# One-hot construction for the picked tables: work split between the scalar and vector engines, with the semaphores that go with it

A Trainium2 kernel in raw Bass, reviewed for correctness before it was run.

## The reference

~~~python
import numpy as np
import jax
import jax.numpy as jnp
def _softmax(x, axis=-1):
    return jax.nn.softmax(x, axis=axis)
def _gelu(x):
    return jax.nn.gelu(x, approximate=True)
def _silu(x):
    return jax.nn.silu(x)
def _sigmoid(x):
    return jax.nn.sigmoid(x)
def _layernorm(x, axis=-1, eps=1e-05):
    m = jnp.mean(x, axis=axis, keepdims=True)
    v = jnp.var(x, axis=axis, keepdims=True)
    return (x - m) / jnp.sqrt(v + eps)
def _scatter_add(tgt, idx, src, axis=0):
    return tgt.at[idx].add(src)
def _segment_sum(src, seg, n):
    return jax.ops.segment_sum(src, seg, n)
kernel_name = 'mk_dlrm_tower_d1_rec_r8_c52220'
def setup_inputs(seed: int=0):
    np.random.seed(seed)
    _w = jnp.asarray
    def _rec_inputs():
        import jax
        import jax.numpy as jnp
        _tk = jax.random.key(seed)
        ids = jnp.stack([jax.random.randint(jax.random.fold_in(_tk, 200 + f), (512,), 0, v, jnp.int32) for f, v in enumerate([1000, 1000, 1250, 125000, 12500, 12500, 1000, 1000, 12500, 12500, 12500, 12500, 12500, 1250, 12500, 1250, 12500, 1250, 1000, 1000, 1000, 1000, 1000, 1000, 1000, 1000])], axis=1)
        tbl_0 = 0.05 * jax.random.normal(jax.random.fold_in(_tk, 500 + 0), (1000, 128), jnp.float32)
        tbl_1 = 0.05 * jax.random.normal(jax.random.fold_in(_tk, 500 + 1), (1000, 128), jnp.float32)
        tbl_2 = 0.05 * jax.random.normal(jax.random.fold_in(_tk, 500 + 2), (1250, 128), jnp.float32)
        tbl_3 = 0.05 * jax.random.normal(jax.random.fold_in(_tk, 500 + 3), (125000, 128), jnp.float32)
        tbl_4 = 0.05 * jax.random.normal(jax.random.fold_in(_tk, 500 + 4), (12500, 128), jnp.float32)
        tbl_5 = 0.05 * jax.random.normal(jax.random.fold_in(_tk, 500 + 5), (12500, 128), jnp.float32)
        tbl_6 = 0.05 * jax.random.normal(jax.random.fold_in(_tk, 500 + 6), (1000, 128), jnp.float32)
        tbl_7 = 0.05 * jax.random.normal(jax.random.fold_in(_tk, 500 + 7), (1000, 128), jnp.float32)
        tbl_8 = 0.05 * jax.random.normal(jax.random.fold_in(_tk, 500 + 8), (12500, 128), jnp.float32)
        tbl_9 = 0.05 * jax.random.normal(jax.random.fold_in(_tk, 500 + 9), (12500, 128), jnp.float32)
        tbl_10 = 0.05 * jax.random.normal(jax.random.fold_in(_tk, 500 + 10), (12500, 128), jnp.float32)
        tbl_11 = 0.05 * jax.random.normal(jax.random.fold_in(_tk, 500 + 11), (12500, 128), jnp.float32)
        tbl_12 = 0.05 * jax.random.normal(jax.random.fold_in(_tk, 500 + 12), (12500, 128), jnp.float32)
        tbl_13 = 0.05 * jax.random.normal(jax.random.fold_in(_tk, 500 + 13), (1250, 128), jnp.float32)
        tbl_14 = 0.05 * jax.random.normal(jax.random.fold_in(_tk, 500 + 14), (12500, 128), jnp.float32)
        tbl_15 = 0.05 * jax.random.normal(jax.random.fold_in(_tk, 500 + 15), (1250, 128), jnp.float32)
        tbl_16 = 0.05 * jax.random.normal(jax.random.fold_in(_tk, 500 + 16), (12500, 128), jnp.float32)
        tbl_17 = 0.05 * jax.random.normal(jax.random.fold_in(_tk, 500 + 17), (1250, 128), jnp.float32)
        tbl_18 = 0.05 * jax.random.normal(jax.random.fold_in(_tk, 500 + 18), (1000, 128), jnp.float32)
        tbl_19 = 0.05 * jax.random.normal(jax.random.fold_in(_tk, 500 + 19), (1000, 128), jnp.float32)
        tbl_20 = 0.05 * jax.random.normal(jax.random.fold_in(_tk, 500 + 20), (1000, 128), jnp.float32)
        tbl_21 = 0.05 * jax.random.normal(jax.random.fold_in(_tk, 500 + 21), (1000, 128), jnp.float32)
        tbl_22 = 0.05 * jax.random.normal(jax.random.fold_in(_tk, 500 + 22), (1000, 128), jnp.float32)
        tbl_23 = 0.05 * jax.random.normal(jax.random.fold_in(_tk, 500 + 23), (1000, 128), jnp.float32)
        tbl_24 = 0.05 * jax.random.normal(jax.random.fold_in(_tk, 500 + 24), (1000, 128), jnp.float32)
        tbl_25 = 0.05 * jax.random.normal(jax.random.fold_in(_tk, 500 + 25), (1000, 128), jnp.float32)
        _rk = jax.random.fold_in(_tk, 7)
        r_dense_proj = -0.000520686 + 1.00062 * jax.random.normal(jax.random.fold_in(_rk, 101), (512, 128), jnp.float32)
        W_top1 = 0.0405887 * jax.random.normal(jax.random.fold_in(_tk, 801), (607, 512), jnp.float32)
        W_top2 = 0.0441942 * jax.random.normal(jax.random.fold_in(_tk, 802), (512, 256), jnp.float32)
        W_top3 = 0.0625 * jax.random.normal(jax.random.fold_in(_tk, 803), (256, 1), jnp.float32)
        b_top1 = jnp.zeros((512,), jnp.float32)
        b_top2 = jnp.zeros((256,), jnp.float32)
        return (r_dense_proj, ids, tbl_0, tbl_1, tbl_2, tbl_3, tbl_4, tbl_5, tbl_6, tbl_7, tbl_8, tbl_9, tbl_10, tbl_11, tbl_12, tbl_13, tbl_14, tbl_15, tbl_16, tbl_17, tbl_18, tbl_19, tbl_20, tbl_21, tbl_22, tbl_23, tbl_24, tbl_25, W_top1, b_top1, W_top2, b_top2, W_top3)
    r_dense_proj, ids, tbl_0, tbl_1, tbl_2, tbl_3, tbl_4, tbl_5, tbl_6, tbl_7, tbl_8, tbl_9, tbl_10, tbl_11, tbl_12, tbl_13, tbl_14, tbl_15, tbl_16, tbl_17, tbl_18, tbl_19, tbl_20, tbl_21, tbl_22, tbl_23, tbl_24, tbl_25, W_top1, b_top1, W_top2, b_top2, W_top3 = _rec_inputs()
    def _L0_rec_setup():
        import jax, jax.numpy as jnp
        import numpy as np
        key = jax.random.key(seed)
        k1, k2 = jax.random.split(key)
        B, N_SPARSE, D = (2048, 26, 128)
        dense_proj = jax.random.normal(k1, (B, D), dtype=jnp.float32)
        sparse_embs = jax.random.normal(k2, (B, N_SPARSE, D), dtype=jnp.float32)
        return {'dense_proj': dense_proj, 'sparse_embs': sparse_embs}
    _L0_rec_all = _L0_rec_setup()
    _L0_rec_in = {k: v for k, v in _L0_rec_all.items() if k in ()}
    del _L0_rec_all
    return {'r_dense_proj': r_dense_proj, 'ids': ids, 'tbl_0': tbl_0, 'tbl_1': tbl_1, 'tbl_2': tbl_2, 'tbl_3': tbl_3, 'tbl_4': tbl_4, 'tbl_5': tbl_5, 'tbl_6': tbl_6, 'tbl_7': tbl_7, 'tbl_8': tbl_8, 'tbl_9': tbl_9, 'tbl_10': tbl_10, 'tbl_11': tbl_11, 'tbl_12': tbl_12, 'tbl_13': tbl_13, 'tbl_14': tbl_14, 'tbl_15': tbl_15, 'tbl_16': tbl_16, 'tbl_17': tbl_17, 'tbl_18': tbl_18, 'tbl_19': tbl_19, 'tbl_20': tbl_20, 'tbl_21': tbl_21, 'tbl_22': tbl_22, 'tbl_23': tbl_23, 'tbl_24': tbl_24, 'tbl_25': tbl_25, 'W_top1': W_top1, 'b_top1': b_top1, 'W_top2': W_top2, 'b_top2': b_top2, 'W_top3': W_top3}
def reference(r_dense_proj, ids, tbl_0, tbl_1, tbl_2, tbl_3, tbl_4, tbl_5, tbl_6, tbl_7, tbl_8, tbl_9, tbl_10, tbl_11, tbl_12, tbl_13, tbl_14, tbl_15, tbl_16, tbl_17, tbl_18, tbl_19, tbl_20, tbl_21, tbl_22, tbl_23, tbl_24, tbl_25, W_top1, b_top1, W_top2, b_top2, W_top3):
    import jax
    import jax.numpy as jnp
    def _L0_rec_ref(dense_proj, sparse_embs):
        import jax, jax.numpy as jnp
        import numpy as np
        all_vecs = jnp.concatenate([dense_proj[:, None, :], sparse_embs], axis=1)
        n = all_vecs.shape[1]
        interactions = jnp.einsum('bnd,bmd->bnm', all_vecs, all_vecs)
        rows, cols = np.triu_indices(n, k=1)
        interact_flat = interactions[:, rows, cols]
        return jnp.concatenate([dense_proj, interact_flat], axis=1)
    e = jnp.stack([tbl_0[ids[:, 0]], tbl_1[ids[:, 1]], tbl_2[ids[:, 2]], tbl_3[ids[:, 3]], tbl_4[ids[:, 4]], tbl_5[ids[:, 5]], tbl_6[ids[:, 6]], tbl_7[ids[:, 7]], tbl_8[ids[:, 8]], tbl_9[ids[:, 9]], tbl_10[ids[:, 10]], tbl_11[ids[:, 11]], tbl_12[ids[:, 12]], tbl_13[ids[:, 13]], tbl_14[ids[:, 14]], tbl_15[ids[:, 15]], tbl_16[ids[:, 16]], tbl_17[ids[:, 17]], tbl_18[ids[:, 18]], tbl_19[ids[:, 19]], tbl_20[ids[:, 20]], tbl_21[ids[:, 21]], tbl_22[ids[:, 22]], tbl_23[ids[:, 23]], tbl_24[ids[:, 24]], tbl_25[ids[:, 25]]], axis=1)
    z = _L0_rec_ref(r_dense_proj, e)
    z = z.reshape(z.shape[0], -1)
    h = jnp.concatenate([z, r_dense_proj], axis=1)
    h = jnp.maximum(h @ W_top1 + b_top1, 0.0)
    h = jnp.maximum(h @ W_top2 + b_top2, 0.0)
    y = h @ W_top3
    return y
_drawn_inputs = setup_inputs
def setup_inputs(seed=0):
    import zlib
    import numpy as np
    out = dict(_drawn_inputs(seed))
    spreads = {'b_top1': (0.0, 0.1), 'b_top2': (0.0, 0.1)}
    factors = {}
    for name, (base, spread) in spreads.items():
        noise = np.random.default_rng([zlib.crc32(name.encode()), seed]).standard_normal(out[name].shape)
        drawn = base * np.exp(spread * noise) if base else spread * noise
        out[name] = jnp.asarray(drawn.astype(out[name].dtype))
    for name, factor in factors.items():
        out[name] = (out[name] * factor).astype(out[name].dtype)
    return out
~~~

## The kernel before

This version passed the check below.

~~~python
import concourse.bass as bass
from concourse import mybir
from contextlib import ExitStack
BATCH = 512
DIM = 128
TABLES = 26
VECS = TABLES + 1
TILE = 128
TILES = BATCH // TILE
HALF = TILE // 2
Y_TILES = [(0, 2), (2, 3), (3, 4)]
HID1 = 512
HID2 = 256
S1 = HID1 // 128
S2 = HID2 // 128
QUADS = 4
PER_QUAD = HALF // QUADS
CHUNKS = 4
LAYERS = [[(27, 23), (10, 7)],
          [(27, 0), (14, 11)],
          [(27, 4), (19, 15), (4, 0)],
          [(27, 8), (22, 19), (7, 3)]]
PICK_TABLES = [7, 18, 19, 20, 21, 22, 23, 24, 25]
GATHER_TABLES = [f for f in range(TABLES) if f not in PICK_TABLES]
PICKED = len(PICK_TABLES)
GATHERED = len(GATHER_TABLES)
PICK_ROWS = 1000
PER_PART = 8
PICK_PARTS = PICK_ROWS // PER_PART
PIECE = PER_PART // 2
PARTS_A = 112
GROUPS = [(f, min(4, GATHERED - f)) for f in range(0, GATHERED, 4)]
NG = len(GROUPS)
WARM_UPS = 12
TURNS_AFTER = {1: [(0, 0)], 2: [(0, 1)], 3: [(0, 2)], 4: [(0, 3), (0, 4)], 5: [(1, 0)], 6: [(1, 1)], 8: [(1, 2)]}
def build_dlrm(nc, a, y_out):
    fp32 = mybir.dt.float32
    fp32r = mybir.dt.float32r
    fp16 = mybir.dt.float16
    bf16 = mybir.dt.bfloat16
    i32 = mybir.dt.int32
    ALU = mybir.AluOpType
    ACT = mybir.ActivationFunctionType
    ctx = ExitStack()
    with ctx:
        def sb(name, shape, dt=fp32):
            return ctx.enter_context(nc.sbuf_tensor(name, shape, dt))
        def bank(name):
            return ctx.enter_context(nc.psum_tensor(name, [128, 512], fp32))
        def sem(name):
            return ctx.enter_context(nc.semaphore(name))
        ids = sb("ids", [128, TILES, GATHERED], i32)
        rows = [sb(f"rows{i}", [128, GATHERED, DIM]) for i in range(2)]
        vecs = sb("vecs", [128, BATCH, VECS])
        dense = sb("dense", [128, BATCH])
        pairs = sb("pairs", [128, CHUNKS, BATCH])
        w1 = sb("w1", [128, CHUNKS, HID1])
        w1_dense = sb("w1_dense", [128, HID1])
        w1_dense_both = sb("w1_dense_both", [128, 2, HID1])
        w2 = sb("w2", [128, S1, HID2])
        w3 = sb("w3", [128, S2])
        b1 = sb("b1", [128, S1])
        b2 = sb("b2", [128, S2])
        identity = sb("identity", [128, 128])
        h1 = [sb(f"h1_{i}", [128, S1, TILE]) for i in range(2)]
        h2 = sb("h2", [128, S2, BATCH])
        y = sb("y", [1, BATCH])
        minus_first = sb("minus_first", [PICK_PARTS, 1])
        pick_ids = [sb(f"pick_ids{i}", [128, BATCH], i32) for i in range(2)]
        offset = [sb(f"offset{i}", [PICK_PARTS, BATCH], fp16) for i in range(2)]
        table = [sb(f"table{i}", [PICK_PARTS, PER_PART, DIM]) for i in range(2)]
        table_hi = [sb(f"table_hi{i}", [PICK_PARTS, PER_PART, DIM], fp32r) for i in range(2)]
        table_lo = [sb(f"table_lo{i}", [PICK_PARTS, PER_PART, DIM], fp32r) for i in range(2)]
        distance = sb("distance", [PICK_PARTS, BATCH], fp16)
        act_probe = sb("act_probe", [1, 2])
        blank = sb("blank", [128, 512], bf16)
        one = sb("one", [PICK_PARTS, 1])
        minus_last = sb("minus_last", [PICK_PARTS, 1])
        onehot = [sb(f"onehot{i}", [PICK_PARTS, PIECE, BATCH], fp32r) for i in range(2)]
        turned = [bank(f"turned{i}") for i in range(2)]
        gram = [bank(f"gram{i}") for i in range(2)]
        shared = [bank(f"shared{i}") for i in range(2)]
        h2_sum = [bank(f"h2_sum{i}") for i in range(S2)]
        y_sum = turned[0][0:1, :]
        ids_in = sem("ids_in")
        minus_first_in = sem("minus_first_in")
        dense_in = sem("dense_in")
        w1_in = sem("w1_in")
        w1_dense_in = sem("w1_dense_in")
        w2_in = sem("w2_in")
        small_in = sem("small_in")
        pick_ids_in = [sem(f"pick_ids_in{i}") for i in range(2)]
        table_in = [sem(f"table_in{i}") for i in range(2)]
        rows_in = [[sem(f"rows_in{i}_{g}") for g in range(NG)] for i in range(2)]
        identity_zero = sem("identity_zero")
        identity_ready = sem("identity_ready")
        pairs_zero = sem("pairs_zero")
        w1_dense_ready = sem("w1_dense_ready")
        dense_placed = sem("dense_placed")
        table_hi_ready = sem("table_hi_ready")
        table_lo_ready = sem("table_lo_ready")
        offset_ready = sem("offset_ready")
        onehot_ready = sem("onehot_ready")
        distance_ready = sem("distance_ready")
        last_onehot_ready = sem("last_onehot_ready")
        act_constants_ready = sem("act_constants_ready")
        blank_zero = sem("blank_zero")
        onehot_used = sem("onehot_used")
        picked_placed = sem("picked_placed")
        turned_ready = sem("turned_ready")
        turned_placed = sem("turned_placed")
        gram_ready = sem("gram_ready")
        layer_act = sem("layer_act")
        layer_dve = sem("layer_dve")
        pairs_act = sem("pairs_act")
        pairs_dve = sem("pairs_dve")
        h1_sum_ready = sem("h1_sum_ready")
        h1_ready = sem("h1_ready")
        h2_sum_ready = sem("h2_sum_ready")
        h2_ready = sem("h2_ready")
        y_sum_ready = sem("y_sum_ready")
        y_ready = sem("y_ready")
        y_stored = sem("y_stored")
        block = ctx.enter_context(nc.Block())
        def load_pick_ids(eng, u):
            if u >= 2:
                eng.wait_ge(offset_ready, u - 1)
            eng.dma_start(pick_ids[u % 2][:, :], a["pick_ids"][u:u + 1, :].to_broadcast([128, BATCH])
                          ).then_inc(pick_ids_in[u % 2], 16)
        def load_table(eng, u):
            if u >= 2:
                eng.wait_ge(table_hi_ready, u - 1)
                eng.wait_ge(table_lo_ready, u - 1)
            of = a[f"tbl_{PICK_TABLES[u]}"].rearrange("(p r) d -> p r d", r=PER_PART)
            to = table[u % 2]
            eng.dma_start(to[0:PARTS_A, :, :], of[0:PARTS_A]).then_inc(table_in[u % 2], 16)
            eng.dma_start(to[PARTS_A:PICK_PARTS, :, :], of[PARTS_A:PICK_PARTS]).then_inc(table_in[u % 2], 16)
        @block.sync
        def _(sp):
            sp.dma_start(ids[:, :, :], a["ids"]).then_inc(ids_in, 16)
            load_table(sp, 0)
            load_pick_ids(sp, 1)
            load_table(sp, 1)
            sp.dma_start(dense[:, :], a["dense_t"]).then_inc(dense_in, 16)
            for u in range(2, PICKED):
                load_pick_ids(sp, u)
                load_table(sp, u)
            sp.dma_start(w1_dense_both[:, :, :], a["w1_dense"]).then_inc(w1_dense_in, 16)
            sp.dma_start(w1[:, :, :], a["w1_pairs"]).then_inc(w1_in, 16)
            sp.dma_start(b1[:, :], a["b1"]).then_inc(small_in, 16)
            sp.dma_start(b2[:, :], a["b2"]).then_inc(small_in, 16)
            sp.dma_start(w3[:, :], a["w3"]).then_inc(small_in, 16)
            sp.dma_start(w2[:, :, :], a["w2"]).then_inc(w2_in, 16)
            sp.wait_ge(y_ready, len(Y_TILES))
            sp.dma_start(y_out, y[:, :]).then_inc(y_stored, 16)
            sp.wait_ge(y_stored, 16)
        @block.gpsimd
        def _(pool):
            nc.gpsimd.memset(identity[:, :], 0.0).then_inc(identity_zero, 1)
            pool.wait_ge(identity_zero, 1)
            nc.gpsimd.affine_select(out=identity[:, :], in_=identity[:, :], compare_op=ALU.not_equal,
                                    fill=1.0, base=0, pattern=[[-1, 128]],
                                    channel_multiplier=1).then_inc(identity_ready, 1)
            pool.wait_ge(ids_in, 16)
            for t in range(TILES):
                for g, (f0, n) in enumerate(GROUPS):
                    if t >= 2:
                        pool.wait_ge(turned_ready, NG * (t - 2) + g + 1)
                    for f in range(f0, f0 + n):
                        pool.indirect_dma_start(
                            rows[t % 2][:, f, :], None, a[f"tbl_{GATHER_TABLES[f]}"],
                            bass.IndirectOffsetOnAxis(ids[:, t, f:f + 1], 0)).then_inc(rows_in[t % 2][g], 16)
        @block.tensor
        def _(pe):
            def keep_warm(count, free_bank):
                for _ in range(count):
                    nc.tensor.matmul(free_bank[:, :], blank[:, 0:128], blank[:, :], start=True, stop=True)
            def pick(u):
                if u >= 2:
                    pe.wait_ge(picked_placed, u - 1)
                for c0, part in [(0, 0), (0, 1), (PIECE, 0), (PIECE, 1)]:
                    if c0 == 0:
                        pe.wait_ge((table_hi_ready, table_lo_ready)[part], u + 1)
                    for c in range(c0, c0 + PIECE):
                        if part == 0 and c < PER_PART - 1:
                            pe.wait_ge(onehot_ready, (PER_PART - 1) * u + c + 1)
                        elif part == 0:
                            pe.wait_ge(last_onehot_ready, u + 1)
                        last = nc.tensor.matmul(shared[u % 2][:, :], (table_hi, table_lo)[part][u % 2][:, c, :],
                                                onehot[c0 // PIECE][:, c - c0, :],
                                                start=c == 0 and part == 0, stop=c == PER_PART - 1 and part == 1)
                    if part == 1:
                        last.then_inc(onehot_used, 1)
            def turn(t, g):
                k = t * NG + g
                f0, n = GROUPS[g]
                pe.wait_ge(rows_in[t % 2][g], 16 * n * (t // 2 + 1))
                if k >= 2:
                    pe.wait_ge(turned_placed, k - 1)
                for u in range(n):
                    last = nc.tensor.transpose(turned[k % 2][:, u * 128:(u + 1) * 128],
                                               rows[t % 2][:, f0 + u, :], identity[:, :])
                last.then_inc(turned_ready, 1)
            def products(t, half):
                if half == 0:
                    pe.wait_ge(turned_placed, NG * (t + 1))
                if t == 0 and half == 0:
                    pe.wait_ge(dense_placed, 1)
                    pe.wait_ge(picked_placed, PICKED)
                if t >= 1:
                    pe.wait_ge(pairs_act, 2 * t + half - 1)
                    pe.wait_ge(pairs_dve, 2 * t + half - 1)
                for i in range(PER_QUAD):
                    for j in range(QUADS):
                        x = vecs[:, t * TILE + half * HALF + PER_QUAD * j + i, :]
                        last = nc.tensor.matmul(gram[half][32 * j:32 * j + VECS, i * VECS:(i + 1) * VECS],
                                                x, x, start=True, stop=True)
                last.then_inc(gram_ready, 1)
            def layer1(t, slices=range(S1)):
                cols = slice(t * TILE, (t + 1) * TILE)
                if t == 0:
                    pe.wait_ge(dense_in, 16)
                    pe.wait_ge(w1_in, 16)
                    pe.wait_ge(w1_dense_ready, 1)
                for s in slices:
                    if S1 * t + s >= 2:
                        pe.wait_ge(h1_ready, S1 * t + s - 1)
                    o = slice(s * 128, (s + 1) * 128)
                    out = shared[s % 2][:, 0:TILE]
                    nc.tensor.matmul(out, w1_dense[:, o], dense[:, cols], start=True, stop=False)
                    if s == 0:
                        pe.wait_ge(pairs_act, 2 * (t + 1))
                        pe.wait_ge(pairs_dve, 2 * (t + 1))
                    for c in range(CHUNKS):
                        last = nc.tensor.matmul(out, w1[:, c, o], pairs[:, c, cols],
                                                start=False, stop=c == CHUNKS - 1)
                    last.then_inc(h1_sum_ready, 1)
            def layer2(t):
                if t == 0:
                    pe.wait_ge(w2_in, 16)
                else:
                    pe.wait_ge(h2_ready, S2 * t)
                for o in range(S2):
                    for s in range(S1):
                        if o == 0:
                            pe.wait_ge(h1_ready, S1 * t + s + 1)
                        last = nc.tensor.matmul(h2_sum[o][:, 0:TILE], w2[:, s, o * 128:(o + 1) * 128],
                                                h1[t % 2][:, s, :], start=s == 0, stop=s == S1 - 1)
                    last.then_inc(h2_sum_ready, 1)
            def layer3(k):
                t0, t1 = Y_TILES[k]
                if k == 0:
                    pe.wait_ge(small_in, 48)
                else:
                    pe.wait_ge(y_ready, k)
                cols = slice(t0 * TILE, t1 * TILE)
                for o in range(S2):
                    pe.wait_ge(h2_ready, S2 * (t1 - 1) + o + 1)
                    last = nc.tensor.matmul(y_sum[:, cols], w3[:, o:o + 1], h2[:, o, cols],
                                            start=o == 0, stop=o == S2 - 1)
                last.then_inc(y_sum_ready, 1)
            pe.wait_ge(blank_zero, 1)
            keep_warm(WARM_UPS, h2_sum[1])
            for u in range(PICKED):
                pick(u)
                if u == 0:
                    pe.wait_ge(identity_ready, 1)
                for t, g in TURNS_AFTER.get(u, []):
                    turn(t, g)
            products(0, 0)
            turn(1, 3)
            products(0, 1)
            turn(1, 4)
            keep_warm(2, h2_sum[1])
            products(1, 0)
            turn(2, 0)
            keep_warm(2, h2_sum[1])
            layer1(0, [0])
            products(1, 1)
            layer1(0, [1])
            turn(2, 1)
            layer1(0, [2])
            turn(2, 2)
            layer1(0, [3])
            turn(2, 3)
            layer1(1, [0])
            turn(2, 4)
            layer1(1, [1])
            products(2, 0)
            layer2(0)
            products(2, 1)
            layer1(1, [2, 3])
            turn(3, 0)
            turn(3, 1)
            layer1(2, [0, 1])
            turn(3, 2)
            layer2(1)
            turn(3, 3)
            turn(3, 4)
            layer1(2, [2])
            pe.wait_ge(h2_ready, 2 * S2)
            keep_warm(1, h2_sum[1])
            products(3, 0)
            layer1(2, [3])
            products(3, 1)
            layer2(2)
            pe.wait_ge(turned_placed, NG * TILES)
            layer3(0)
            keep_warm(1, turned[1])
            layer1(3)
            layer3(1)
            layer2(3)
            layer3(2)
        def place_pairs(eng, copy, h, js, layer_sem):
            def put(layer, q):
                rows_n, first = LAYERS[q][layer]
                for j in js:
                    src = gram[h % 2][32 * j:32 * j + rows_n, 0:PER_QUAD * VECS]
                    b0 = h * HALF + PER_QUAD * j
                    last = copy(pairs[32 * q:32 * q + rows_n, :, b0:b0 + PER_QUAD],
                                src.rearrange("n (i m) -> n m i", m=VECS)[:, first:first + CHUNKS, :])
                return last
            for q in range(QUADS):
                last = put(0, q)
            last.then_inc(layer_sem, 1)
            eng.wait_ge(layer_sem, 2 * h + 1)
            put(1, 2)
            put(1, 3).then_inc(layer_sem, 1)
            put(1, 0)
            put(1, 1)
            eng.wait_ge(layer_sem, 2 * h + 2)
            put(2, 2)
            return put(2, 3)
        @block.scalar
        def _(act):
            def place_turned(t, g):
                k = t * NG + g
                f0, n = GROUPS[g]
                act.wait_ge(turned_ready, k + 1)
                nc.scalar.copy(vecs[:, t * TILE:(t + 1) * TILE, 1 + f0:1 + f0 + n].rearrange("d b n -> d n b"),
                               turned[k % 2][:, 0:n * 128].rearrange("d (n b) -> d n b", n=n)
                               ).then_inc(turned_placed, 1)
            def find_offset(u):
                act.wait_ge(pick_ids_in[u % 2], 16 * (u // 2 + 1))
                if u >= 2:
                    act.wait_ge(onehot_ready, (PER_PART - 1) * (u - 1))
                    act.wait_ge(distance_ready, u - 1)
                nc.scalar.activation(offset[u % 2][:, :], pick_ids[u % 2][0:PICK_PARTS, :], ACT.Identity,
                                     bias=minus_first[:, 0:1]).then_inc(offset_ready, 1)
            def find_distance(u):
                act.wait_ge(offset_ready, u + 1)
                if u >= 1:
                    act.wait_ge(last_onehot_ready, u)
                nc.scalar.activation(distance[:, :], offset[u % 2][:, :], ACT.Abs, bias=minus_last[:, 0:1]
                                     ).then_inc(distance_ready, 1)
            def last_chunk(u):
                if u >= 1:
                    act.wait_ge(onehot_used, 2 * u)
                act.wait_ge(distance_ready, u + 1)
                nc.scalar.activation(onehot[1][:, PIECE - 1, :], distance[:, :], ACT.Relu, bias=one[:, 0:1], scale=-1.0
                                     ).then_inc(last_onehot_ready, 1)
            def split_table(u):
                act.wait_ge(table_in[u % 2], 32 * (u // 2 + 1))
                if u >= 2:
                    act.wait_ge(onehot_used, 2 * (u - 1))
                nc.scalar.copy(table_hi[u % 2][:, :, :], table[u % 2][:, :, :]).then_inc(table_hi_ready, 1)
            def place_picked(u):
                act.wait_ge(onehot_used, 2 * (u + 1))
                nc.scalar.copy(vecs[:, :, 1 + GATHERED + u], shared[u % 2][:, :]).then_inc(picked_placed, 1)
            def act_pairs(h):
                act.wait_ge(gram_ready, h + 1)
                place_pairs(act, nc.scalar.copy, h, (0, 2), layer_act).then_inc(pairs_act, 1)
            def relu1(t, slices=range(S1)):
                if t >= 2:
                    act.wait_ge(h2_sum_ready, S2 * (t - 1))
                for s in slices:
                    act.wait_ge(h1_sum_ready, S1 * t + s + 1)
                    nc.scalar.activation(h1[t % 2][:, s, :], shared[s % 2][:, 0:TILE],
                                         ACT.Relu, bias=b1[:, s:s + 1]).then_inc(h1_ready, 1)
            load_pick_ids(act, 0)
            act.dma_start(minus_first[:, :], a["minus_first"]).then_inc(minus_first_in, 16)
            act.wait_ge(act_constants_ready, 3)
            nc.scalar.activation(act_probe[:, 1:2], act_probe[:, 0:1], ACT.Relu)
            split_table(0)
            find_distance(0)
            last_chunk(0)
            act.wait_ge(minus_first_in, 16)
            find_offset(1)
            split_table(1)
            find_distance(1)
            find_offset(2)
            act.wait_ge(dense_in, 16)
            nc.scalar.copy(vecs[:, :, 0], dense[:, :]).then_inc(dense_placed, 1)
            for u in range(PICKED):
                if u + 1 < PICKED:
                    last_chunk(u + 1)
                if u + 2 < PICKED:
                    split_table(u + 2)
                place_picked(u)
                if u + 3 < PICKED:
                    find_offset(u + 3)
                if u + 2 < PICKED:
                    find_distance(u + 2)
                for t, g in TURNS_AFTER.get(u, []):
                    place_turned(t, g)
            act.wait_ge(pairs_zero, 1)
            act_pairs(0)
            place_turned(1, 3)
            place_turned(1, 4)
            act_pairs(1)
            place_turned(2, 0)
            act.wait_ge(small_in, 48)
            act_pairs(2)
            relu1(0, [0])
            act_pairs(3)
            relu1(0, [1])
            place_turned(2, 1)
            relu1(0, [2])
            place_turned(2, 2)
            relu1(0, [3])
            place_turned(2, 3)
            relu1(1, [0])
            place_turned(2, 4)
            relu1(1, [1])
            act_pairs(4)
            act_pairs(5)
            relu1(1, [2, 3])
            place_turned(3, 0)
            place_turned(3, 1)
            relu1(2, [0, 1])
            place_turned(3, 2)
            place_turned(3, 3)
            place_turned(3, 4)
            relu1(2, [2])
            act_pairs(6)
            relu1(2, [3])
            act_pairs(7)
            relu1(3)
        @block.vector
        def _(dve):
            def relu2(t):
                for o in range(S2):
                    dve.wait_ge(h2_sum_ready, S2 * t + o + 1)
                    nc.vector.tensor_scalar(h2[:, o, t * TILE:(t + 1) * TILE], h2_sum[o][:, 0:TILE],
                                            b2[:, o:o + 1], 0.0, ALU.add, ALU.max).then_inc(h2_ready, 1)
            def place_y(k):
                dve.wait_ge(y_sum_ready, k + 1)
                cols = slice(Y_TILES[k][0] * TILE, Y_TILES[k][1] * TILE)
                nc.vector.tensor_copy(y[:, cols], y_sum[:, cols]).then_inc(y_ready, 1)
            def dve_pairs(h):
                dve.wait_ge(gram_ready, h + 1)
                place_pairs(dve, nc.vector.tensor_copy, h, (1, 3), layer_dve).then_inc(pairs_dve, 1)
            def make_low(u):
                dve.wait_ge(table_hi_ready, u + 1)
                if u >= 2:
                    dve.wait_ge(onehot_used, 2 * (u - 1))
                nc.vector.tensor_tensor(table_lo[u % 2][:, :, :], table[u % 2][:, :, :],
                                        table_hi[u % 2][:, :, :].bitcast(fp32), ALU.subtract
                                        ).then_inc(table_lo_ready, 1)
            def compare(u, half):
                if u >= 1:
                    dve.wait_ge(onehot_used, 2 * (u - 1) + half + 1)
                for k in range(PIECE - half):
                    nc.vector.tensor_scalar(onehot[half][:, k, :], offset[u % 2][:, :], float(half * PIECE + k),
                                            None, ALU.is_equal).then_inc(onehot_ready, 1)
            nc.vector.memset(blank[:, :], 0.0).then_inc(blank_zero, 1)
            nc.vector.memset(act_probe[:, :], 0.0).then_inc(act_constants_ready, 1)
            nc.vector.memset(one[:, :], 1.0).then_inc(act_constants_ready, 1)
            nc.vector.memset(minus_last[:, :], 1.0 - PER_PART).then_inc(act_constants_ready, 1)
            nc.vector.memset(pairs[:, :, :], 0.0).then_inc(pairs_zero, 1)
            dve.wait_ge(pick_ids_in[0], 16)
            dve.wait_ge(minus_first_in, 16)
            nc.vector.tensor_scalar(offset[0][:, :], pick_ids[0][0:PICK_PARTS, :], minus_first[:, 0:1], None,
                                    ALU.add).then_inc(offset_ready, 1)
            dve.wait_ge(offset_ready, 1)
            compare(0, 0)
            make_low(0)
            compare(0, 1)
            for u in range(1, PICKED):
                make_low(u)
                dve.wait_ge(offset_ready, u + 1)
                compare(u, 0)
                compare(u, 1)
            dve.wait_ge(w1_dense_in, 16)
            nc.vector.tensor_tensor(w1_dense[:, :], w1_dense_both[:, 0, :], w1_dense_both[:, 1, :],
                                    ALU.add).then_inc(w1_dense_ready, 1)
            dve.wait_ge(pairs_zero, 1)
            for h in range(5):
                dve_pairs(h)
            dve.wait_ge(small_in, 48)
            relu2(0)
            dve_pairs(5)
            relu2(1)
            dve_pairs(6)
            dve_pairs(7)
            relu2(2)
            place_y(0)
            place_y(1)
            relu2(3)
            place_y(2)
def kernel(**inputs):
    import numpy as _np
    import concourse.bacc as _bacc
    from concourse import mybir as _mybir
    from concourse.bass_utils import run_bass_kernel_spmd as _run
    x = {k: _np.asarray(v) for k, v in inputs.items()}
    W1 = x["W_top1"]
    number = [0] + [1 + f for f in GATHER_TABLES + PICK_TABLES]
    row_of = {}
    for n in range(VECS):
        for m in range(n + 1, VECS):
            row_of[n, m] = DIM + len(row_of)
    n_pairs = len(row_of)
    w1_pairs = _np.zeros((128, CHUNKS, HID1), W1.dtype)
    for q in range(QUADS):
        for c in range(CHUNKS):
            for n in range(VECS):
                m = [first for rows_n, first in LAYERS[q] if n < rows_n][-1] + c
                k = row_of.pop(tuple(sorted((number[n], number[m]))), None)
                if k is not None:
                    w1_pairs[32 * q + n, c] = W1[k]
    assert not row_of
    ids = x["ids"]
    arrays = {
        "ids": ids[:, GATHER_TABLES].reshape(TILES, 128, GATHERED).transpose(1, 0, 2),
        "pick_ids": ids[:, PICK_TABLES].T,
        "minus_first": -PER_PART * _np.arange(PICK_PARTS, dtype=_np.float32)[:, None],
        "dense_t": x["r_dense_proj"].T,
        "w1_dense": _np.stack([W1[:DIM], W1[DIM + n_pairs:]], axis=1),
        "w1_pairs": w1_pairs,
        "w2": x["W_top2"].reshape(S1, 128, HID2).transpose(1, 0, 2),
        "w3": x["W_top3"].reshape(S2, 128).T,
        "b1": x["b_top1"].reshape(S1, 128).T,
        "b2": x["b_top2"].reshape(S2, 128).T,
    }
    for f in range(TABLES):
        arrays[f"tbl_{f}"] = x[f"tbl_{f}"]
    nc = _bacc.Bacc("TRN2", target_bir_lowering=False, num_devices=1)
    arrays = {k: _np.ascontiguousarray(v) for k, v in arrays.items()}
    aps = {k: nc.dram_tensor(f"in_{k}", v.shape, _mybir.dt.from_np(v.dtype), kind="ExternalInput").ap()
           for k, v in arrays.items()}
    y_out = nc.dram_tensor("out_y", (BATCH, 1), _mybir.dt.float32, kind="ExternalOutput").ap()
    build_dlrm(nc, aps, y_out.rearrange("b o -> o b"))
    r = _run(nc, [{f"in_{k}": v for k, v in arrays.items()}], core_ids=[0])
    return r.results[0]["out_y"]
~~~

## The change

The kernel looks up nine small tables by multiplying split table rows with one-hot matrices. Before, the vector engine built seven of the eight one-hot chunks per table, and the scalar engine built the eighth through an Abs and a Relu activation. This version builds all eight with `is_equal` on the vector engine. It drops the `distance` buffer, two constants and three semaphores, and leaves the scalar engine less work in each pick.

~~~diff
--- before.py
+++ after.py
@@ -70,13 +70,10 @@
         offset = [sb(f"offset{i}", [PICK_PARTS, BATCH], fp16) for i in range(2)]
         table = [sb(f"table{i}", [PICK_PARTS, PER_PART, DIM]) for i in range(2)]
         table_hi = [sb(f"table_hi{i}", [PICK_PARTS, PER_PART, DIM], fp32r) for i in range(2)]
         table_lo = [sb(f"table_lo{i}", [PICK_PARTS, PER_PART, DIM], fp32r) for i in range(2)]
-        distance = sb("distance", [PICK_PARTS, BATCH], fp16)
         act_probe = sb("act_probe", [1, 2])
         blank = sb("blank", [128, 512], bf16)
-        one = sb("one", [PICK_PARTS, 1])
-        minus_last = sb("minus_last", [PICK_PARTS, 1])
         onehot = [sb(f"onehot{i}", [PICK_PARTS, PIECE, BATCH], fp32r) for i in range(2)]
         turned = [bank(f"turned{i}") for i in range(2)]
         gram = [bank(f"gram{i}") for i in range(2)]
         shared = [bank(f"shared{i}") for i in range(2)]
@@ -100,11 +97,9 @@
         table_hi_ready = sem("table_hi_ready")
         table_lo_ready = sem("table_lo_ready")
         offset_ready = sem("offset_ready")
         onehot_ready = sem("onehot_ready")
-        distance_ready = sem("distance_ready")
-        last_onehot_ready = sem("last_onehot_ready")
-        act_constants_ready = sem("act_constants_ready")
+        act_probe_zero = sem("act_probe_zero")
         blank_zero = sem("blank_zero")
         onehot_used = sem("onehot_used")
         picked_placed = sem("picked_placed")
         turned_ready = sem("turned_ready")
@@ -181,12 +176,10 @@
                 for c0, part in [(0, 0), (0, 1), (PIECE, 0), (PIECE, 1)]:
                     if c0 == 0:
                         pe.wait_ge((table_hi_ready, table_lo_ready)[part], u + 1)
                     for c in range(c0, c0 + PIECE):
-                        if part == 0 and c < PER_PART - 1:
-                            pe.wait_ge(onehot_ready, (PER_PART - 1) * u + c + 1)
-                        elif part == 0:
-                            pe.wait_ge(last_onehot_ready, u + 1)
+                        if part == 0:
+                            pe.wait_ge(onehot_ready, PER_PART * u + c + 1)
                         last = nc.tensor.matmul(shared[u % 2][:, :], (table_hi, table_lo)[part][u % 2][:, c, :],
                                                 onehot[c0 // PIECE][:, c - c0, :],
                                                 start=c == 0 and part == 0, stop=c == PER_PART - 1 and part == 1)
                     if part == 1:
@@ -342,24 +335,11 @@
                                ).then_inc(turned_placed, 1)
             def find_offset(u):
                 act.wait_ge(pick_ids_in[u % 2], 16 * (u // 2 + 1))
                 if u >= 2:
-                    act.wait_ge(onehot_ready, (PER_PART - 1) * (u - 1))
-                    act.wait_ge(distance_ready, u - 1)
+                    act.wait_ge(onehot_ready, PER_PART * (u - 1))
                 nc.scalar.activation(offset[u % 2][:, :], pick_ids[u % 2][0:PICK_PARTS, :], ACT.Identity,
                                      bias=minus_first[:, 0:1]).then_inc(offset_ready, 1)
-            def find_distance(u):
-                act.wait_ge(offset_ready, u + 1)
-                if u >= 1:
-                    act.wait_ge(last_onehot_ready, u)
-                nc.scalar.activation(distance[:, :], offset[u % 2][:, :], ACT.Abs, bias=minus_last[:, 0:1]
-                                     ).then_inc(distance_ready, 1)
-            def last_chunk(u):
-                if u >= 1:
-                    act.wait_ge(onehot_used, 2 * u)
-                act.wait_ge(distance_ready, u + 1)
-                nc.scalar.activation(onehot[1][:, PIECE - 1, :], distance[:, :], ACT.Relu, bias=one[:, 0:1], scale=-1.0
-                                     ).then_inc(last_onehot_ready, 1)
             def split_table(u):
                 act.wait_ge(table_in[u % 2], 32 * (u // 2 + 1))
                 if u >= 2:
                     act.wait_ge(onehot_used, 2 * (u - 1))
@@ -378,30 +358,24 @@
                     nc.scalar.activation(h1[t % 2][:, s, :], shared[s % 2][:, 0:TILE],
                                          ACT.Relu, bias=b1[:, s:s + 1]).then_inc(h1_ready, 1)
             load_pick_ids(act, 0)
             act.dma_start(minus_first[:, :], a["minus_first"]).then_inc(minus_first_in, 16)
-            act.wait_ge(act_constants_ready, 3)
+            act.wait_ge(act_probe_zero, 1)
             nc.scalar.activation(act_probe[:, 1:2], act_probe[:, 0:1], ACT.Relu)
             split_table(0)
-            find_distance(0)
-            last_chunk(0)
             act.wait_ge(minus_first_in, 16)
+            act.wait_ge(offset_ready, 1)
             find_offset(1)
             split_table(1)
-            find_distance(1)
             find_offset(2)
             act.wait_ge(dense_in, 16)
             nc.scalar.copy(vecs[:, :, 0], dense[:, :]).then_inc(dense_placed, 1)
             for u in range(PICKED):
-                if u + 1 < PICKED:
-                    last_chunk(u + 1)
                 if u + 2 < PICKED:
                     split_table(u + 2)
                 place_picked(u)
                 if u + 3 < PICKED:
                     find_offset(u + 3)
-                if u + 2 < PICKED:
-                    find_distance(u + 2)
                 for t, g in TURNS_AFTER.get(u, []):
                     place_turned(t, g)
             act.wait_ge(pairs_zero, 1)
             act_pairs(0)
@@ -459,15 +433,13 @@
                                         ).then_inc(table_lo_ready, 1)
             def compare(u, half):
                 if u >= 1:
                     dve.wait_ge(onehot_used, 2 * (u - 1) + half + 1)
-                for k in range(PIECE - half):
+                for k in range(PIECE):
                     nc.vector.tensor_scalar(onehot[half][:, k, :], offset[u % 2][:, :], float(half * PIECE + k),
                                             None, ALU.is_equal).then_inc(onehot_ready, 1)
             nc.vector.memset(blank[:, :], 0.0).then_inc(blank_zero, 1)
-            nc.vector.memset(act_probe[:, :], 0.0).then_inc(act_constants_ready, 1)
-            nc.vector.memset(one[:, :], 1.0).then_inc(act_constants_ready, 1)
-            nc.vector.memset(minus_last[:, :], 1.0 - PER_PART).then_inc(act_constants_ready, 1)
+            nc.vector.memset(act_probe[:, :], 0.0).then_inc(act_probe_zero, 1)
             nc.vector.memset(pairs[:, :, :], 0.0).then_inc(pairs_zero, 1)
             dve.wait_ge(pick_ids_in[0], 16)
             dve.wait_ge(minus_first_in, 16)
             nc.vector.tensor_scalar(offset[0][:, :], pick_ids[0][0:PICK_PARTS, :], minus_first[:, 0:1], None,
~~~

## The check

The check is the build for the chip, then a run in the instruction-level simulator with its race detector on. The run must end, and the outputs must be finite and agree with the reference within bounds. The ways it can end:

A. it passes
B. a data race: two accesses to the same memory (SBUF, PSUM or DRAM) that nothing orders, a PSUM bank conflict among them
C. a semaphore race: a wait that different increments can meet, or an increment or clear that is not ordered with a wait and can change what the wait sees
D. deadlock or hang: instructions wait on each other for ever, whether the build finds the cycle, the simulator stops, or the run times out
E. NaN or inf turns up in an output or on the way
F. wrong values: finite, but they differ from the reference by more than the check allows
G. a read of memory that was never written or still holds another tile's data, or an access out of bounds
H. the build refuses the kernel: no space, an operand or instruction that the hardware rules do not allow, or a check of the builder such as low-precision accumulation
I. the chip stops the program with an error

## The review, before the run

The edit concerns `onehot`, `offset` and `act_probe`, the semaphores `onehot_ready` and `offset_ready`, and the edges that the removed semaphores used to carry.

**Counts on `onehot_ready`.** `compare(u, half)` now loops `for k in range(PIECE)`, so each table adds 4 + 4 = 8, all from the vector engine in program order. Chunk c of table u brings the count to 8u + c + 1, and PE waits on `PER_PART * u + c + 1`. The last wait is 72, and 9 × 8 = 72. The `part == 1` matmuls reread chunks already awaited in `part == 0`. Nothing still expects 7 per table.

**Reuse of `onehot`.** `compare(u, half)` waits for `onehot_used >= 2*(u-1)+half+1`. PE increments once after the low part of each half, so this value means pick(u-1) has finished that half. Chunk 7, `onehot[1][:, 3, :]`, now falls under the same wait as its three neighbours. The scalar engine no longer writes the buffer.

**Reuse of `offset`.** `find_offset(u)` overwrites the slot of u-2. It waits on `onehot_ready >= PER_PART * (u - 1)`, which covers all eight compares of table u-2. The other former reader, `find_distance`, is gone, so dropping the `distance_ready` wait loses nothing.

**`offset_ready`, the place that deserves the least trust.** It has two incrementing engines: vector for table 0, scalar for tables 1 to 8. Formerly `find_distance(0)` made the scalar engine wait for the first increment. Without a replacement, `find_offset(1)` could supply count 1 and release the vector engine or SP too early. The new `act.wait_ge(offset_ready, 1)` stands before `find_offset(1)`, so the order is kept. The total is 1 + 8 = 9, which matches the vector wait of u + 1 = 9 for u = 8. `load_pick_ids(u)` waits for u - 1, so the conversion of u-2 has finished.

**Progress at the start.** The scalar engine waits for `act_probe_zero`, table 0, `minus_first` and offset 0. The vector engine produces offset 0 from two DMAs that the scalar engine has already issued. `find_offset(2)` needs `onehot_ready` 8. That needs `make_low(0)`, hence `table_hi_ready` 1, which `split_table(0)` gave earlier. `load_pick_ids(2)` needs only `offset_ready` 1.

**Progress in the loop.** In trip u, `find_offset(u+3)` needs the compares of u+1. Those need offset u+1, made in trip u-2 or the prologue. They also need `table_hi` u+1, made in trip u-1 or the prologue, and pick(u), which `place_picked(u)` has already awaited. No placement of a later turn is needed.

PE's turns after pick(u) wait on placements at least two groups back. For example, k = 4 needs `turned_placed` 3, given in trip 3. `split_table(u+2)` needs table u+2, whose load waits for `table_hi` and `table_lo` of table u. No cycle appears.

**Transitive edges lost.** `last_onehot_ready` also told PE how far the scalar engine had come. Every PE dependency on that engine has its own wait: `table_hi_ready`, `picked_placed`, `turned_placed`, `dense_placed`, `pairs_act`, `h1_ready`. The scalar engine's old `onehot_used >= 2*u` wait in `last_chunk` is repeated in `split_table` and `place_picked`.

**`act_probe`.** The memset increments `act_probe_zero` and the scalar engine waits for 1, so the probe reads initialised memory and its write follows the memset.

**Numerics.** Offsets are integers between -992 and 999, exact in fp16. `is_equal` against 7.0 gives the same 0 or 1 as relu(1 - |x - 7|). The fp32r output form is the one the other chunks already used in the passing version.

**Other checks.** PSUM banks and matmul start/stop flags are unchanged. SBUF and semaphore use shrink. No reference to a removed name (`distance`, `one`, `minus_last`, `last_chunk`, `find_distance`, `act_constants_ready`) remains. The vector engine gets more work per table, which affects time only.

Chances: A 95%, B 1%, C 1%, D 1%, E 0.3%, F 0.7%, G 0.3%, H 0.5%, I 0.2%.

Forecast: A

## The result

The version passed the check. It also gave the right result on a Trainium2 chip.

## An earlier try

An earlier version of this change failed with a semaphore race:

~~~text
SemaphoreRace: Activation (I-1424) increments semaphore 128:offset_ready from 1 to 2 and is not ordered after SP (I-60)'s wait for it >= 1, which can be met by DVE (I-1758) (incremented it to 1) and also by this update: on hardware the wait may pass after either.
~~~

From that version to this one:

~~~diff
--- before.py
+++ after.py
@@ -363,6 +363,7 @@
             nc.scalar.activation(act_probe[:, 1:2], act_probe[:, 0:1], ACT.Relu)
             split_table(0)
             act.wait_ge(minus_first_in, 16)
+            act.wait_ge(offset_ready, 1)
             find_offset(1)
             split_table(1)
             find_offset(2)
~~~

## Why

The riskiest place is `offset_ready`, because two engines increment it. The vector engine gives the first count after it writes `offset[0]`. The scalar engine gives the other eight through `find_offset(1)` to `find_offset(8)`.

Two waits for count 1 depend on that first increment. SP's `load_pick_ids` for table 2 runs `eng.wait_ge(offset_ready, u - 1)` and then overwrites `pick_ids[0]`. The vector engine runs `dve.wait_ge(offset_ready, 1)` and then compares against `offset[0]`.

In the version before, `find_distance(0)` held `act.wait_ge(offset_ready, u + 1)`, which is a wait for 1, ahead of `find_offset(1)`. The change removed that function, and with it a wait that had a second use.

The earlier try decides this point. It differs from the passing version by one line, `act.wait_ge(offset_ready, 1)`. Without it, the scalar engine's waits up to `find_offset(1)` were for the probe memset, table 0, `minus_first` and its own ids, and none of these follows the vector engine's first increment; the `onehot_ready` wait applies only when `u >= 2`. The checker reported that SP's wait for 1 could be met by the vector engine's increment or by the scalar engine's.

If the scalar engine's came first, SP could reload `pick_ids[0]` before the vector engine had read it. The same reasoning reaches the vector engine's own wait, though the message names only SP's.

The added line does not make the scalar engine wait for SP. It orders the two increments, so any count of 1 or more proves that the vector engine's increment has happened. The passing run accepted that.

The later increments come from one engine in code order. The total is 1 + 8 = 9, which equals the vector engine's last wait, `u + 1` at u = 8.

The second place is the change from seven to eight on `onehot_ready`. `compare` now does `for k in range(PIECE)` for both halves, so each table gives 8. PE waits on `PER_PART * u + c + 1`, whose last value is 72 = 9 × 8.

Had PE kept a factor of 7, its last wait would have been 64, and it could have read chunks not yet written. Had `find_offset` kept `(PER_PART - 1) * (u - 1)`, then for u = 2 it would have waited for 7, and `offset[0]` could have been overwritten while the eighth compare still read it. No run of either slip is shown.

The third place is the reuse of `onehot[1][:, 3, :]`, now written by the vector engine. It falls under `dve.wait_ge(onehot_used, 2 * (u - 1) + half + 1)`. For half 1 this is 2u, which PE reaches only after the low-part matmuls of the previous table's second half.

`distance_ready` guarded a buffer and a reader that are gone. `last_onehot_ready` guarded the reuse of that buffer too, and told PE that chunk 7 was written, which the eighth count of `onehot_ready` now does. The scalar engine's other waits on `onehot_used` remain in `split_table` and `place_picked`.

The numbers hold because the offsets lie between -992 and 999, whole numbers that fp16 holds exactly. `is_equal` against 7.0 gives the same 0 or 1 as the old relu(1 - |x - 7|).

The evidence does not settle whether the earlier try would have given wrong values on a chip, nor whether other waits would have been reported after the first. It also shows no times, so it does not tell whether moving the eighth chunk to the vector engine gained anything.

## On a chip

The chip run returned the right result, but one correct run does not exercise every timing of the engines, so the ordering argument rests on the code and the race detector. The Trainium skill's page "VectorE: DVE Perf Modes" says that a vector instruction which reads what the one before it wrote, with no semaphore between them, can read stale data on trn2; the code's `dve.wait_ge(offset_ready, 1)` closes that for `offset[0]`, provided the count comes from the vector engine's own write. Nothing shown says whether the version without the added scalar wait would misbehave on a chip.

## The review in hindsight

The review was right, and the step that decided it was its paragraph on `offset_ready`. It counted two incrementing engines and saw that "Formerly `find_distance(0)` made the scalar engine wait for the first increment." It then found the replacement line in front of `find_offset(1)`. It also stated the danger without the line: `find_offset(1)` "could supply count 1 and release the vector engine or SP too early". The checker stopped the earlier try for that possibility, with SP's wait for 1 named.

Under "Transitive edges lost" it also asked what the removed waits on `last_onehot_ready` and `onehot_used` had ordered beyond their own buffers, and did not stop at checking that the removed names were unused. The counts of 8 per table, 72 in total, and 9 on `offset_ready` are correct. No real flaw shows against the result.

## What to carry to other kernels

When a change deletes an instruction, list every wait that goes with it and ask what each one ordered besides the deleted work. Where two engines increment one semaphore, check that each later increment is ordered after the earlier ones, or a wait for a low count can be met by the wrong engine; here a single restored wait separated the failing version from the passing one. When the number of increments per trip changes, recompute every wait on that semaphore, including those on other engines.
